# A change to a kernel

A Trainium2 kernel in raw Bass. Each change is traced through the code before it is run; then its result is given, and at the end why.

## The inputs

From the reference program:

~~~python
kernel_name = 'mk_gnn_resnorm_d1_gnn_r8_3713f8'
_drawn_inputs = setup_inputs
def setup_inputs(seed: int=0):
    np.random.seed(seed)
    _w = jnp.asarray
    def _rec_inputs():
        import jax
        import jax.numpy as jnp
        _gk = jax.random.key(seed)
        x = -0.000202 + 1 * jax.random.normal(jax.random.fold_in(_gk, 1), (6250, 128), jnp.float32)
        src = jax.random.randint(jax.random.fold_in(_gk, 2), (200000,), 0, 6250, jnp.int32)
        dst = jnp.minimum((6250 * jax.random.uniform(jax.random.fold_in(_gk, 3), (200000,)) ** 2.0).astype(jnp.int32), 49999)
        _o = jnp.argsort(dst, stable=True)
        src = src[_o]
        dst = dst[_o]
        edge_attr_64 = -7.08334e-05 + 0.999895 * jax.random.normal(jax.random.fold_in(_gk, 11), (200000, 64), jnp.float32)
        return (x, src, dst, edge_attr_64)
    x, src, dst, edge_attr_64 = _rec_inputs()
    def _L0_gnn_setup():
        import jax, jax.numpy as jnp
        import numpy as np
        N = 6250
        E = 75000
        HID = 128
        EDIM = 64
        BN_EPS = 1e-05
        key = jax.random.key(seed)
        ks = jax.random.split(key, 10)
        s = 1.0 / np.sqrt(HID)
        se = 1.0 / np.sqrt(EDIM)
        return {'x': jax.random.normal(ks[0], (N, HID), jnp.float32), 'edge_attr': jax.random.normal(ks[1], (E, EDIM), jnp.float32), 'We': jax.random.uniform(ks[2], (EDIM, HID), jnp.float32, -se, se), 'be': jnp.zeros((HID,), jnp.float32), 'W1': jax.random.uniform(ks[3], (HID, HID), jnp.float32, -s, s), 'b1': jnp.zeros((HID,), jnp.float32), 'W2': jax.random.uniform(ks[4], (HID, HID), jnp.float32, -s, s), 'b2': jnp.zeros((HID,), jnp.float32), 'gamma': jnp.ones((HID,), jnp.float32), 'beta': jnp.zeros((HID,), jnp.float32), 'eps': jnp.zeros((), jnp.float32), 'edge_index': jax.random.randint(ks[5], (2, E), 0, N, jnp.int32)}
    _L0_gnn_all = _L0_gnn_setup()
    _L0_gnn_in = {k: v for k, v in _L0_gnn_all.items() if k in ('We', 'be', 'W1', 'b1', 'W2', 'b2', 'gamma', 'beta', 'eps')}
    del _L0_gnn_all
    return {'x': x, 'src': src, 'dst': dst, 'edge_attr_64': edge_attr_64, 'L0_gnn_We': _L0_gnn_in['We'], 'L0_gnn_be': _L0_gnn_in['be'], 'L0_gnn_W1': _L0_gnn_in['W1'], 'L0_gnn_b1': _L0_gnn_in['b1'], 'L0_gnn_W2': _L0_gnn_in['W2'], 'L0_gnn_b2': _L0_gnn_in['b2'], 'L0_gnn_gamma': _L0_gnn_in['gamma'], 'L0_gnn_beta': _L0_gnn_in['beta'], 'L0_gnn_eps': _L0_gnn_in['eps']}
def setup_inputs(seed=0):
    import zlib
    import numpy as np
    out = dict(_drawn_inputs(seed))
    spreads = {'L0_gnn_be': (0.0, 0.1),
     'L0_gnn_b1': (0.0, 2.0),
     'L0_gnn_b2': (0.0, 2.0),
     'L0_gnn_gamma': (1.0, 0.2),
     'L0_gnn_beta': (0.0, 0.1)}
    factors = {}
    for name, (base, spread) in spreads.items():
        noise = np.random.default_rng([zlib.crc32(name.encode()), seed]).standard_normal(out[name].shape)
        drawn = base * np.exp(spread * noise) if base else spread * noise
        out[name] = jnp.asarray(drawn.astype(out[name].dtype))
    for name, factor in factors.items():
        out[name] = (out[name] * factor).astype(out[name].dtype)
    return out
~~~

## The kernel

This version passes the check below.

~~~python
import concourse.bass as bass
from concourse import mybir
from contextlib import ExitStack
def gine_layer_kernel(
    nc: bass.Bass,
    x: bass.AP,
    xt: bass.AP,
    src_loop: bass.AP,
    src_row: bass.AP,
    src_col: bass.AP,
    dst_tiles: bass.AP,
    dst_last: bass.AP,
    eat: bass.AP,
    we: bass.AP,
    be: bass.AP,
    w1: bass.AP,
    b1: bass.AP,
    w2: bass.AP,
    b2: bass.AP,
    gamma: bass.AP,
    beta: bass.AP,
    eps: bass.AP,
    out: bass.AP,
):
    fp32 = mybir.dt.float32
    i32 = mybir.dt.int32
    bf16 = mybir.dt.bfloat16
    ALU = mybir.AluOpType
    ACT = mybir.ActivationFunctionType
    AX = mybir.AxisListType
    P = 128
    N, HID = x.shape
    EDIM, E = eat.shape
    K = EDIM + 1
    BN_EPS = LN_EPS = 1e-5
    GROUP = 4
    WIN = 64
    SPAN = src_loop.shape[2] // GROUP
    PARTS = 2
    SLOTS = SPAN * PARTS
    TILES = SPAN * GROUP
    ITERS = src_loop.shape[0] // PARTS
    FULL = E // P
    REST = E - FULL * P
    GE = GROUP * P
    LOOPED = ITERS * SLOTS
    LASTT = FULL - LOOPED * GROUP
    GROUPS = LOOPED + 1
    LASTG = LOOPED
    assert 0 <= LASTT < GROUP and REST > 0
    NBLK = -(-N // P)
    GBLK = -(-GROUPS // P)
    START = 1
    PIECE = -(-NBLK // (SPAN - 1))
    PIECES = [(b, min(PIECE, NBLK - b)) for b in range(0, NBLK, PIECE)]
    NQ = len(PIECES)
    AHEAD = 1
    CH = 480
    EARLY = 12
    EARLY_N = EARLY * CH
    TAIL = (N - EARLY_N) // 4 * 2
    CHUNKS = [(c * CH, CH) for c in range(EARLY)] + [(EARLY_N, TAIL), (EARLY_N + TAIL, N - EARLY_N - TAIL)]
    BATCHES = [(0, 4), (4, 12), (16, 12), (28, 12), (40, 9)]
    assert BATCHES[-1][0] + BATCHES[-1][1] == NBLK and SPAN >= 4
    BANK = 512
    WALL = -(-N // BANK)
    SPLIT = [(0, 7), (7, WALL)]
    ctx = ExitStack()
    with ctx:
        def sb(name, shape, dt=fp32):
            return ctx.enter_context(nc.sbuf_tensor(name, shape, dt))
        def sem(name):
            return ctx.enter_context(nc.semaphore(name))
        accT = sb("accT", [HID, N + WIN])
        xT = sb("xT", [HID, N])
        ea = [sb(f"ea{h}", [K, TILES * P]) for h in range(PARTS)]
        xg = sb("xg", [P, SLOTS, GROUP, HID])
        msg = sb("msg", [P, 2, GROUP, HID])
        hot = sb("hot", [P, 2, GROUP, WIN])
        idxb = [sb(f"idxb{h}", [P, TILES], i32) for h in range(PARTS)]
        idx_last = sb("idx_last", [P, GROUP], i32)
        rel = sb("rel", [P, FULL + 1])
        base = sb("base", [P, GROUPS])
        basei = sb("basei", [P, GROUPS], i32)
        over = sb("over", [P, 2])
        overT = sb("overT", [1, 1])
        flag = sb("flag", [1, 2], i32)
        flagf = sb("flagf", [1, 4])
        iota_i = sb("iota_i", [P, WIN], i32)
        ident = sb("ident", [P, P])
        epsc = sb("epsc", [P, 2])
        ones = sb("ones", [P, P])
        wea = sb("wea", [K, HID])
        w1s = sb("w1s", [HID, HID])
        w2s = sb("w2s", [HID, HID])
        par = sb("par", [HID, 5])
        b1s, b2s, gms, bts, eps1 = (par[:, j:j + 1] for j in range(5))
        x3 = sb("x3", [P, NBLK, 3, HID], bf16)
        node = sb("node", [P, NBLK], i32)
        srcb = [sb(f"srcb{h}", [P, P], i32) for h in range(PARTS)]
        sel = sb("sel", [P, 2, PIECE, P], bf16)
        got = sb("got", [P, 3, HID])
        bnst = sb("bnst", [HID, len(CHUNKS), 6])
        bn = sb("bn", [HID, 8])
        lnst = sb("lnst", [P, NBLK, 6])
        ln = sb("ln", [P, 5, NBLK])
        hot_all = sb("hot_all", [P, N])
        iota_all = sb("iota_all", [P, NBLK * HID])
        h2 = hot_all
        y = iota_all[:, :].rearrange("p (b h) -> p b h", h=HID)
        xrow = y
        h1 = iota_all[:, 0:2 * BANK].rearrange("p (k n) -> p k n", k=2)
        dsti = hot_all[:, 0:FULL + 1].bitcast(i32)
        least = hot_all[:, FULL + 1:FULL + 1 + GROUPS]
        leastT = hot_all[:, FULL + 1 + GROUPS:FULL + 1 + GROUPS + GBLK]
        diag = hot_all[:, 2048:2048 + GBLK * P].rearrange("p (b n) -> p b n", n=P)
        assert FULL + 1 + GROUPS + GBLK <= 2048
        g_idx = sb("g_idx", [P, 1], i32)
        g_ea = sb("g_ea", [K, P])
        g_xg = sb("g_xg", [P, HID])
        g_msg = sb("g_msg", [P, HID])
        g_dst = sb("g_dst", [P, 4])
        ps = ctx.enter_context(nc.psum_tensor("ps", [P, 8, BANK], fp32))
        iota = ps[:, 6, 0:WIN]
        nodes = ps[:, 6, WIN:WIN + NBLK]
        def ps_lin(k):
            return ps[:, k, :].rearrange("p (t n) -> p t n", t=GROUP)
        def ps_win(k):
            return ps[:, 2 + k, 0:WIN]
        s_xrow = sem("s_xrow")
        s_part = [sem("s_hi"), sem("s_mid")]
        s_rest = [sem("s_rest"), sem("s_least")]
        s_srcb = [sem(f"s_srcb{h}") for h in range(PARTS)]
        s_sel = sem("s_sel")
        s_got = sem("s_got")
        s_lo = sem("s_lo")
        s_dve = sem("s_dve")
        s_const = sem("s_const")
        s_apart = sem("s_apart")
        s_small = sem("s_small")
        s_dst = sem("s_dst")
        s_xt = sem("s_xt")
        s_ea = [sem(f"s_ea{h}") for h in range(PARTS)]
        s_idx = [sem(f"s_idx{h}") for h in range(PARTS)]
        s_xg = [sem(f"s_xg{g}") for g in range(SLOTS)]
        s_last = sem("s_last")
        s_pro = sem("s_pro")
        s_tr = sem("s_tr")
        s_we = sem("s_we")
        s_x2 = sem("s_x2")
        s_init = sem("s_init")
        s_lin = sem("s_lin")
        s_pre = sem("s_pre")
        s_msg = sem("s_msg")
        s_hot = sem("s_hot")
        s_win = sem("s_win")
        s_acc = sem("s_acc")
        s_flag = sem("s_flag")
        g_const = sem("g_const")
        g_load = sem("g_load")
        g_gat = sem("g_gat")
        g_lin = sem("g_lin")
        g_vec = sem("g_vec")
        g_sum = sem("g_sum")
        s_agg = sem("s_agg")
        s_m1 = [sem("s_m1"), sem("r_m1")]
        s_h1 = [sem("s_h1"), sem("r_h1")]
        s_m2 = [sem("s_m2"), sem("r_m2")]
        s_h2 = [sem("s_h2"), sem("r_h2")]
        s_redone = sem("s_redone")
        s_st = sem("s_st")
        s_bn = sem("s_bn")
        s_sd = sem("s_sd")
        s_relu = sem("s_relu")
        s_z = sem("s_z")
        s_zt = sem("s_zt")
        s_ln = sem("s_ln")
        s_lsd = sem("s_lsd")
        s_y = [sem(f"s_y{n}") for n in range(len(BATCHES))]
        s_out = sem("s_out")
        block = ctx.enter_context(nc.Block())
        def wait_apart(eng, semaphore, value):
            eng.wait_ge(semaphore, value)
            eng.sem_inc(s_apart, 1)
        LAST = [(j, P) for j in range(LASTT)] + [(LASTT, REST)]
        LAST_E0 = LASTG * GE
        def special(i, g):
            return g % SPAN == SPAN - 1 and not (isinstance(i, int) and i < START)
        def span(i, g):
            return (i - START) * PARTS + g // SPAN
        def picks(i, g):
            return g % SPAN if g % SPAN < NQ and not (isinstance(i, int) and i < START) else None
        def gathered(i, g):
            if special(i, g):
                return i * (16 * (GROUP - 1)) + 16 * (GROUP - 1 + START)
            return (i + 1) * (16 * GROUP)
        def before(i, g):
            if special(i, g):
                return i * (16 * (GROUP - 1)) + 16 * START
            return i * (16 * GROUP)
        def run(eng, iteration, between=None):
            for i in range(START + 1):
                iteration(i)
            with eng.Fori(START + 1, ITERS - AHEAD) as i:
                iteration(i)
            held = between() if between else None
            for i in range(ITERS - AHEAD, ITERS):
                iteration(i)
            return held
        def flags(eng):
            eng.wait_ge(s_flag, 2)
            return (eng.value_load(flag[0:1, 0:1], min_val=0, max_val=1),
                    eng.value_load(flag[0:1, 1:2], min_val=0, max_val=1))
        def early(i, g):
            if not isinstance(i, int) or i < ITERS - AHEAD:
                return []
            at = (i - (ITERS - AHEAD)) * SLOTS + g
            return [c for c in range(EARLY) if c * (AHEAD * SLOTS) // EARLY == at]
        def bank1(c):
            return 4 if c < EARLY else 4 + c % 2
        def bank2(c):
            return 5 if c < EARLY else 6 + c % 2
        def shared(n):
            return (0, 4, 4, 4, 5)[n]
        def zt(b, rows):
            return ps[0:rows, b // 4 % 8, b % 4 * P:(b % 4 + 1) * P]
        @block.sync
        def _(sp):
            def load_part(i, h):
                sp.dma_start(idxb[h][:, :], src_loop[PARTS * i + h]).then_inc(s_idx[h], 16)
                sp.dma_start(ea[h][0:EDIM, :], eat[:, bass.ds((PARTS * i + h) * (TILES * P), TILES * P)])\
                  .then_inc(s_ea[h], 16)
            sp.dma_start(idxb[0][:, :], src_loop[0]).then_inc(s_idx[0], 16)
            sp.dma_start(dsti[:, 0:FULL], dst_tiles).then_inc(s_dst, 16)
            sp.dma_start(dsti[0:REST, FULL:FULL + 1], dst_last).then_inc(s_dst, 16)
            sp.dma_start(ea[0][0:EDIM, :], eat[:, 0:TILES * P]).then_inc(s_ea[0], 16)
            load_part(0, 1)
            for j, r in LAST:
                e0 = LAST_E0 + j * P
                sp.dma_start(idx_last[0:r, j:j + 1], src_col[e0:e0 + r, :]).then_inc(s_last, 16)
            def load_srcb(i, h):
                tile = (i * PARTS + h) * TILES + (TILES - 1)
                sp.dma_start(srcb[h][:, :], src_row[:, bass.ds(tile * P, P)].partition_broadcast(P))\
                  .then_inc(s_srcb[h], 16)
            def iteration(i):
                if isinstance(i, int) and i == 0:
                    return
                for h in range(PARTS):
                    for g in range(h * SPAN, (h + 1) * SPAN):
                        wait_apart(sp, s_xg[g], before(i, g))
                    wait_apart(sp, s_lin, (i - 1) * SLOTS + (h + 1) * SPAN)
                    load_part(i, h)
                    if not isinstance(i, int) or i > START:
                        wait_apart(sp, s_sel, (span(i - 1, h * SPAN) + 1) * NQ)
                    load_srcb(i, h)
            run(sp, iteration)
            sp.wait_ge(s_lin, (ITERS - 1) * SLOTS + SPAN)
            sp.dma_start(ea[0][0:EDIM, 0:E - LAST_E0], eat[:, LAST_E0:E]).then_inc(s_ea[0], 16)
            sp.wait_ge(s_flag, 1)
            many = sp.value_load(flag[0:1, 0:1], min_val=0, max_val=1)
            with sp.If(many > 0):
                def tile(t, r, n):
                    wait_apart(sp, g_sum, n * len(SPLIT))
                    sp.dma_start(g_idx[0:r, :], src_col[bass.ds(t * P, r), :]).then_inc(g_load, 16)
                    sp.dma_start(g_ea[0:EDIM, 0:r], eat[:, bass.ds(t * P, r)]).then_inc(g_load, 16)
                sp.dma_start(g_idx[0:P, :], src_col[0:P, :]).then_inc(g_load, 16)
                sp.dma_start(g_ea[0:EDIM, 0:P], eat[:, 0:P]).then_inc(g_load, 16)
                with sp.Fori(1, FULL) as t:
                    tile(t, P, t)
                tile(FULL, REST, FULL)
            for n, (b0, nb) in enumerate(BATCHES):
                sp.wait_ge(s_y[n], 1 + (shared(n) > 0))
                whole = nb if (b0 + nb) * P <= N else nb - 1
                sp.dma_start(out[b0 * P:(b0 + whole) * P, :].rearrange("(b p) h -> p b h", p=P),
                             y[:, b0:b0 + whole, :]).then_inc(s_out, 16)
                if whole < nb:
                    rows = N - (b0 + whole) * P
                    sp.dma_start(out[(b0 + whole) * P:N, :], y[0:rows, b0 + whole, :]).then_inc(s_out, 16)
            sp.wait_ge(s_out, 16 * (len(BATCHES) + (N % P > 0)))
        @block.gpsimd
        def _(pool):
            pool.memset(ident[:, :], 0.0).then_inc(s_const, 1)
            pool.iota(iota_i[:, :], pattern=[[1, WIN]], base=0, channel_multiplier=0).then_inc(s_const, 1)
            pool.iota(node[:, :], pattern=[[P, NBLK]], base=0, channel_multiplier=1).then_inc(s_const, 1)
            pool.wait_ge(s_const, 3)
            pool.affine_select(out=ident[:, :], in_=ident[:, :], compare_op=ALU.not_equal, fill=1.0,
                               base=0, pattern=[[-1, P]], channel_multiplier=1).then_inc(s_const, 1)
            def gather(slot, j, rows, index, done):
                pool.indirect_dma_start(
                    out=xg[0:rows, slot, j, :], out_offset=None, in_=x,
                    in_offset=bass.IndirectOffsetOnAxis(ap=index, axis=0)).then_inc(done, 16)
            def iteration(i):
                for g in range(SLOTS):
                    h, at = divmod(g * GROUP, TILES)
                    if at == 0:
                        wait_apart(pool, s_idx[h], (i + 1) * 16)
                    if not isinstance(i, int) or i:
                        wait_apart(pool, s_pre, (i - 1) * SLOTS + g + 1)
                    for j in range(GROUP - special(i, g)):
                        gather(g, j, P, idxb[h][:, at + j:at + j + 1], s_xg[g])
            run(pool, iteration)
            pool.wait_ge(s_last, 16 * len(LAST))
            pool.wait_ge(s_pre, (ITERS - 1) * SLOTS + 1)
            for j, r in LAST:
                gather(0, j, r, idx_last[0:r, j:j + 1], s_xg[0])
            pool.wait_ge(s_flag, 1)
            many = pool.value_load(flag[0:1, 0:1], min_val=0, max_val=1)
            with pool.If(many > 0):
                pool.wait_ge(s_h2[0], EARLY)
                pool.iota(iota_all[:, 0:N].bitcast(i32), pattern=[[1, N]], base=0, channel_multiplier=0)\
                    .then_inc(g_const, 1)
                def tile(r, n):
                    wait_apart(pool, g_load, (n + 1) * 32)
                    pool.indirect_dma_start(
                        out=g_xg[0:r, :], out_offset=None, in_=x,
                        in_offset=bass.IndirectOffsetOnAxis(ap=g_idx[0:r, :], axis=0)).then_inc(g_gat, 16)
                with pool.Fori(0, FULL) as t:
                    tile(P, t)
                tile(REST, FULL)
            pool.nop()
        @block.scalar
        def _(act):
            act.wait_ge(s_pro, 1)
            act.activation(epsc[:, 1:2], epsc[:, 0:1], ACT.Sqrt)
            act.dma_start(wea[0:EDIM, :], we).then_inc(s_we, 16)
            act.dma_start(wea[EDIM:K, :], be).then_inc(s_we, 16)
            act.dma_start(eps1, eps.partition_broadcast(P)).then_inc(s_we, 16)
            act.dma_start(xT[:, :], xt).then_inc(s_xt, 16)
            for j, v in enumerate((b1, b2, gamma, beta)):
                act.dma_start(par[:, j:j + 1], v).then_inc(s_small, 16)
            act.dma_start(w1s[:, :], w1).then_inc(s_small, 16)
            act.dma_start(w2s[:, :], w2).then_inc(s_small, 16)
            whole = N // P
            act.wait_ge(s_pro, 2)
            act.dma_start(xrow[:, 0:whole, :], x[0:whole * P, :].rearrange("(b p) h -> p b h", p=P))\
               .then_inc(s_xrow, 16)
            act.dma_start(xrow[0:N - whole * P, whole, :], x[whole * P:N, :]).then_inc(s_xrow, 16)
            act.wait_ge(s_xt, 16)
            act.wait_ge(s_pro, 3)
            act.activation(accT[:, 0:N], xT[:, :], ACT.Copy, scale=bn[:, 7:8]).then_inc(s_init, 1)
            act.activation(xT[:, :], xT[:, :], ACT.Copy, scale=2.0).then_inc(s_x2, 1)
            def hidden(c, z):
                act.wait_ge(s_m1[z], c + 1)
                if c >= 2:
                    act.wait_ge(s_m2[z], c - 1)
                w = CHUNKS[c][1]
                act.activation(h1[:, c % 2, 0:w], ps[:, bank1(c), 0:w], ACT.Relu, bias=b1s).then_inc(s_h1[z], 1)
            def second(c, z):
                act.wait_ge(s_m2[z], c + 1)
                c0, w = CHUNKS[c]
                act.activation(h2[:, c0:c0 + w], ps[:, bank2(c), 0:w], ACT.Identity, bias=b2s)\
                   .then_inc(s_h2[z], 1)
            def part(q, which):
                if which:
                    act.wait_ge(s_rest[0], q + 1)
                else:
                    act.wait_ge(s_xrow, 32)
                a, b = PIECES[q][0], sum(PIECES[q])
                act.activation(x3[:, a:b, which, :], xrow[:, a:b, :], ACT.Copy).then_inc(s_part[which], 1)
            def iteration(i):
                first = isinstance(i, int) and i == 0
                for g in range(SLOTS):
                    n = i * SLOTS + g
                    if special(i, g):
                        act.wait_ge(s_got, span(i, g) * NQ + NQ)
                        act.activation(got[:, 0, :], ps[:, 7, 2 * HID:3 * HID], ACT.Copy).then_inc(s_lo, 1)
                    act.wait_ge(s_pre, n + 1)
                    act.activation(msg[:, g % 2, :, :], msg[:, g % 2, :, :], ACT.Relu).then_inc(s_msg, 1)
                    if isinstance(i, int) and i == START - 1 and g < 2 * NQ:
                        part(g // 2, g % 2)
                    for c in early(i, g):
                        if c == 0:
                            act.wait_ge(s_small, 16 * 6)
                        hidden(c, 0)
                        if c:
                            second(c - 1, 0)
            many, redo = run(act, iteration, lambda: flags(act))
            second(EARLY - 1, 0)
            act.wait_ge(s_pre, LASTG + 1)
            k = LASTG % 2
            act.activation(msg[:, k, 0:LASTT, :], msg[:, k, 0:LASTT, :], ACT.Relu).then_inc(s_msg, 1)
            act.activation(msg[0:REST, k, LASTT, :], msg[0:REST, k, LASTT, :], ACT.Relu).then_inc(s_msg, 1)
            with act.If(redo > 0):
                for c in range(EARLY):
                    hidden(c, 1)
                    second(c, 1)
            for c in range(EARLY, len(CHUNKS)):
                hidden(c, 0)
                if c > EARLY:
                    second(c - 1, 0)
            second(len(CHUNKS) - 1, 0)
            act.wait_ge(s_bn, 1)
            act.activation(bn[:, 3:4], bn[:, 1:2], ACT.Sqrt, bias=epsc[:, 0:1]).then_inc(s_sd, 1)
            act.wait_ge(s_bn, 2)
            def normed(n):
                b0, nb = BATCHES[n]
                a, b = b0 * P, min(N, (b0 + nb) * P)
                act.activation(accT[:, a:b], h2[:, a:b], ACT.Relu, scale=bn[:, 4:5], bias=bn[:, 6:7])\
                   .then_inc(s_relu, 1)
            normed(0)
            normed(1)
            for n, (b0, nb) in enumerate(BATCHES):
                if n + 2 < len(BATCHES):
                    normed(n + 2)
                act.wait_ge(s_ln, 2 * n + 1)
                act.activation(ln[:, 2, b0:b0 + nb], ln[:, 1, b0:b0 + nb], ACT.Sqrt, bias=epsc[:, 0:1],
                               scale=1.0 / HID).then_inc(s_lsd, 1)
                act.wait_ge(s_ln, 2 * n + 2)
                for b in range(b0, b0 + nb - shared(n)):
                    r = min(P, N - b * P)
                    last = act.activation(y[0:r, b, :], zt(b, r), ACT.Identity,
                                          scale=ln[0:r, 3, b:b + 1], bias=ln[0:r, 4, b:b + 1])
                last.then_inc(s_y[n], 1)
        @block.vector
        def _(dve):
            done = [0]
            def step(ins):
                done[0] += 1
                ins.then_inc(s_pro, 1)
                dve.wait_ge(s_pro, done[0])
            step(dve.memset(epsc[:, 0:1], LN_EPS))
            step(dve.memset(xrow[:, NBLK - 1, :], 0.0))
            for h in range(2):
                dve.memset(ea[h][EDIM:K, :], 1.0)
            dve.wait_ge(s_we, 16 * 3)
            step(dve.tensor_scalar_add(bn[:, 7:8], eps1, 1.0))
            dve.memset(accT[:, N:N + WIN], 0.0).then_inc(s_init, 1)
            dve.memset(ones[:, :], 1.0)
            dve.memset(lnst[:, NBLK - 1, :], 0.0)
            dve.memset(leastT[:, :], 0.0)
            dve.wait_ge(s_dst, 32)
            step(dve.memset(least[:, LASTG:GROUPS], float(N)))
            dve.tensor_copy(rel[0:REST, FULL:FULL + 1], dsti[0:REST, FULL:FULL + 1])
            step(dve.tensor_copy(rel[:, 0:FULL], dsti[:, 0:FULL]))
            dve.tensor_reduce(least[:, 0:LOOPED], rel[:, 0:LOOPED * GROUP].rearrange("p (g t) -> p g t", t=GROUP),
                              AX.X, ALU.min)
            if LASTT:
                step(dve.tensor_reduce(least[:, LASTG:GROUPS], rel[:, LOOPED * GROUP:FULL], AX.X, ALU.min))
            step(dve.tensor_tensor(least[0:REST, LASTG:GROUPS], least[0:REST, LASTG:GROUPS],
                                   rel[0:REST, FULL:FULL + 1], ALU.min))
            dve.nop().then_inc(s_tr, 1)
            dve.wait_ge(s_tr, 2)
            for b in range(GBLK):
                w = min(P, GROUPS - b * P)
                last = dve.tensor_reduce(leastT[0:w, b:b + 1], ps[0:w, b, 0:P], AX.X, ALU.min)
            step(last)
            dve.wait_ge(s_const, 4)
            for b in range(GBLK):
                last = dve.tensor_scalar(diag[:, b, :], ident[:, :], leastT[:, b:b + 1], None, ALU.mult)
            last.then_inc(s_tr, 1)
            dve.wait_ge(s_tr, 4)
            step(dve.tensor_copy(base[:, :], ps[:, 4, 0:GROUPS]))
            dve.tensor_copy(basei[:, :], base[:, :])
            dve.tensor_copy(iota, iota_i[:, :])
            dve.tensor_copy(nodes, node[:, :])
            v = rel[:, 0:LOOPED * GROUP].rearrange("p (g t) -> p g t", t=GROUP)
            dve.tensor_tensor(v, v, base[:, 0:LOOPED].unsqueeze(2).to_broadcast([P, LOOPED, GROUP]), ALU.subtract)
            if LASTT:
                dve.tensor_scalar(rel[:, LOOPED * GROUP:FULL], rel[:, LOOPED * GROUP:FULL],
                                  base[:, LASTG:GROUPS], None, ALU.subtract)
            step(dve.tensor_scalar(rel[0:REST, FULL:FULL + 1], rel[0:REST, FULL:FULL + 1],
                                   base[0:REST, LASTG:GROUPS], None, ALU.subtract))
            step(dve.tensor_reduce(over[:, 0:1], rel[:, 0:FULL], AX.X, ALU.max))
            step(dve.tensor_tensor(over[0:REST, 0:1], over[0:REST, 0:1], rel[0:REST, FULL:FULL + 1], ALU.max))
            dve.nop().then_inc(s_tr, 1)
            dve.wait_ge(s_tr, 6)
            step(dve.tensor_reduce(overT[0:1, 0:1], ps[0:1, 5, 0:P], AX.X, ALU.max))
            step(dve.tensor_scalar(flagf[0:1, 0:1], overT[0:1, 0:1], float(WIN), None, ALU.is_ge))
            dve.tensor_copy(flag[0:1, 0:1], flagf[0:1, 0:1]).then_inc(s_flag, 1)
            step(dve.tensor_reduce(flagf[0:1, 1:2], base[0:1, (ITERS - AHEAD) * SLOTS:GROUPS], AX.X, ALU.min))
            step(dve.tensor_scalar(flagf[0:1, 2:3], flagf[0:1, 1:2], float(EARLY_N), None, ALU.is_lt))
            step(dve.tensor_tensor(flagf[0:1, 3:4], flagf[0:1, 2:3], flagf[0:1, 0:1], ALU.max))
            dve.tensor_copy(flag[0:1, 1:2], flagf[0:1, 3:4]).then_inc(s_flag, 1)
            dve.nop().then_inc(s_tr, 1)
            def one_hot(n, k, first):
                if not first:
                    dve.wait_ge(s_win, n - 1)
                t0 = n * GROUP
                dve.tensor_tensor(
                    hot[:, k, :, :],
                    rel[:, bass.ds(t0, GROUP)].unsqueeze(2).to_broadcast([P, GROUP, WIN]),
                    iota.unsqueeze(1).to_broadcast([P, GROUP, WIN]), ALU.is_equal).then_inc(s_hot, 1)
            def add_x(i, g, n, first):
                dve.wait_ge(s_lin, n + 1)
                dve.wait_ge(s_xg[g], gathered(i, g))
                G = GROUP - special(i, g)
                last = dve.tensor_tensor(msg[:, g % 2, 0:G, :], ps_lin(g % 2)[:, 0:G, :], xg[:, g, 0:G, :], ALU.add)
                if G < GROUP:
                    k = span(i, g)
                    dve.wait_ge(s_lo, k + 1)
                    dve.tensor_tensor(got[:, 1, :], ps[:, 7, HID:2 * HID], got[:, 0, :], ALU.add).then_inc(s_dve, 1)
                    dve.wait_ge(s_dve, k * 2 + 1)
                    dve.tensor_tensor(got[:, 2, :], ps[:, 7, 0:HID], got[:, 1, :], ALU.add).then_inc(s_dve, 1)
                    dve.wait_ge(s_dve, k * 2 + 2)
                    last = dve.tensor_tensor(msg[:, g % 2, G, :], ps_lin(g % 2)[:, G, :], got[:, 2, :], ALU.add)
                last.then_inc(s_pre, 1)
            def select(i, g, q):
                h = g // SPAN
                at = span(i, g) * NQ + q
                if q == 0:
                    dve.wait_ge(s_srcb[h], (i - START) * 16 + 16)
                if not isinstance(at, int) or at >= 2:
                    dve.wait_ge(s_got, at - 1)
                b0, nb = PIECES[q]
                dve.tensor_tensor(sel[:, q % 2, 0:nb, :], srcb[h][:, :].unsqueeze(1).to_broadcast([P, nb, P]),
                                  nodes[:, b0:b0 + nb].unsqueeze(2).to_broadcast([P, nb, P]), ALU.is_equal)\
                   .then_inc(s_sel, 1)
            def remains(q, which):
                a, b = PIECES[q][0], sum(PIECES[q])
                dve.wait_ge(s_part[which], q + 1)
                to = xrow[:, a:b, :] if which == 0 else x3[:, a:b, 2, :]
                dve.tensor_tensor(to, xrow[:, a:b, :], x3[:, a:b, which, :], ALU.subtract)\
                   .then_inc(s_rest[which], 1)
            def add_window(n, k, first=False):
                at = dve.value_load(basei[0:1, bass.ds(n, 1)], min_val=0, max_val=N - 1)
                dve.wait_ge(s_win, n + 1)
                if not first:
                    dve.wait_ge(s_acc, n)
                dve.tensor_tensor(accT[:, bass.ds(at, WIN)], accT[:, bass.ds(at, WIN)], ps_win(k), ALU.add)\
                   .then_inc(s_acc, 1)
            def iteration(i):
                first = isinstance(i, int) and i == 0
                for g in range(SLOTS):
                    n = i * SLOTS + g
                    one_hot(n, g % 2, first and g < 2)
                    if picks(i, g) is not None:
                        select(i, g, picks(i, g))
                    add_x(i, g, n, first and g < 2)
                    if not first or g >= 1:
                        if first and g == 1:
                            dve.wait_ge(s_init, 2)
                        add_window(n - 1, (g - 1) % 2, first and g == 1)
                    if isinstance(i, int) and i == START - 1:
                        if g % 2 == 0 and g < 2 * NQ:
                            remains(g // 2, 0)
                        if g % 2 and g >= 3:
                            remains((g - 3) // 2, 1)
                    for c in early(i, g):
                        if c >= 2:
                            stats(c - 2, 0)
            def stats(c, z):
                c0, w = CHUNKS[c]
                dve.wait_ge(s_h2[z], c + 1)
                dve.bn_stats(bnst[:, c, :], h2[:, c0:c0 + w]).then_inc(s_st, 1)
            many, redo = run(dve, iteration, lambda: flags(dve))
            stats(EARLY - 2, 0)
            stats(EARLY - 1, 0)
            n, k = LASTG, LASTG % 2
            dve.wait_ge(s_win, n - 1)
            for j, r in LAST:
                last = dve.tensor_scalar(hot[0:r, k, j, :], iota[0:r, :], rel[0:r, LOOPED * GROUP + j:LOOPED * GROUP + j + 1],
                                         None, ALU.is_equal)
            last.then_inc(s_hot, 1)
            dve.wait_ge(s_lin, n + 1)
            dve.wait_ge(s_xg[0], gathered(ITERS - 1, 0) + 16 * len(LAST))
            for j, r in LAST:
                last = dve.tensor_tensor(msg[0:r, k, j, :], ps_lin(k)[0:r, j, :], xg[0:r, 0, j, :], ALU.add)
            last.then_inc(s_pre, 1)
            add_window(n - 1, (n - 1) % 2)
            add_window(n, k)
            dve.wait_ge(s_acc, GROUPS)
            with dve.If(many > 0):
                dve.memset(g_ea[EDIM:K, :], 1.0).then_inc(g_const, 1)
                dve.wait_ge(g_const, 2)
                dve.tensor_copy(iota_all[:, 0:N], iota_all[:, 0:N].bitcast(i32)).then_inc(g_const, 1)
                dve.wait_ge(g_const, 3)
                STEPS = 8
                def tile(t, g, r, n):
                    def wait(k):
                        dve.wait_ge(g_vec, n * STEPS + k)
                    dve.tensor_scalar(g_dst[0:r, 0:1], rel[0:r, bass.ds(t, 1)], float(WIN), None, ALU.is_ge)\
                       .then_inc(g_vec, 1)
                    dve.tensor_scalar(g_dst[0:r, 1:2], rel[0:r, bass.ds(t, 1)], base[0:r, bass.ds(g, 1)], 1.0,
                                      ALU.add, ALU.add).then_inc(g_vec, 1)
                    wait(2)
                    dve.tensor_tensor(g_dst[0:r, 2:3], g_dst[0:r, 0:1], g_dst[0:r, 1:2], ALU.mult).then_inc(g_vec, 1)
                    wait(3)
                    dve.tensor_scalar_add(g_dst[0:r, 3:4], g_dst[0:r, 2:3], -1.0).then_inc(g_vec, 1)
                    wait(4)
                    dve.tensor_scalar(hot_all[0:r, :], iota_all[0:r, 0:N], g_dst[0:r, 3:4], None, ALU.is_equal)
                    dve.wait_ge(g_lin, n + 1)
                    dve.wait_ge(g_gat, (n + 1) * 16)
                    dve.tensor_tensor(g_msg[0:r, :], ps[0:r, 7, 0:HID], g_xg[0:r, :], ALU.add).then_inc(g_vec, 1)
                    wait(5)
                    dve.tensor_scalar_max(g_msg[0:r, :], g_msg[0:r, :], 0.0).then_inc(g_vec, 1)
                    for m, (a, b) in enumerate(SPLIT):
                        dve.wait_ge(g_sum, n * len(SPLIT) + m + 1)
                        c0, c1 = a * BANK, min(N, b * BANK)
                        dve.tensor_tensor(accT[:, c0:c1], accT[:, c0:c1],
                                          ps[:, 0:b - a, :].rearrange("p a n -> p (a n)")[:, 0:c1 - c0], ALU.add)\
                           .then_inc(g_vec, 1)
                    wait(STEPS)
                with dve.Fori(0, LOOPED) as g:
                    for j in range(GROUP):
                        tile(g * GROUP + j, g, P, g * GROUP + j)
                for j, r in LAST:
                    tile(LOOPED * GROUP + j, LASTG, r, LOOPED * GROUP + j)
            dve.nop().then_inc(s_agg, 1)
            with dve.If(redo > 0):
                for c, (c0, w) in enumerate(CHUNKS[0:EARLY]):
                    dve.wait_ge(s_h2[1], c + 1)
                    last = dve.bn_stats(bnst[:, c, :], h2[:, c0:c0 + w])
                last.then_inc(s_redone, 1)
                dve.wait_ge(s_redone, 1)
            for c in range(EARLY, len(CHUNKS)):
                stats(c, 0)
            dve.wait_ge(s_st, len(CHUNKS))
            done[0] = len(CHUNKS)
            def stat(ins):
                done[0] += 1
                ins.then_inc(s_st, 1)
                dve.wait_ge(s_st, done[0])
            dve.bn_aggr(bn[:, 0:2], bnst[:, :, :].rearrange("p a b -> p (a b)")).then_inc(s_bn, 1)
            dve.wait_ge(s_bn, 1)
            dve.wait_ge(s_sd, 1)
            stat(dve.reciprocal(bn[:, 5:6], bn[:, 3:4]))
            stat(dve.tensor_tensor(bn[:, 4:5], bn[:, 5:6], gms, ALU.mult))
            stat(dve.tensor_tensor(bn[:, 2:3], bn[:, 4:5], bn[:, 0:1], ALU.mult))
            dve.tensor_tensor(bn[:, 6:7], bts, bn[:, 2:3], ALU.subtract).then_inc(s_bn, 1)
            for n, (b0, nb) in enumerate(BATCHES):
                dve.wait_ge(s_zt, n + 1)
                for b in range(b0, b0 + nb):
                    r = min(P, N - b * P)
                    last = dve.bn_stats(lnst[0:r, b, :], zt(b, r))
                stat(last)
                me, qe, mo, qo = (lnst[:, b0:b0 + nb, j] for j in (1, 2, 4, 5))
                m, v, u, w = (ln[:, j, b0:b0 + nb] for j in (0, 1, 3, 4))
                dve.tensor_tensor(u, me, mo, ALU.subtract)
                dve.tensor_tensor(m, me, mo, ALU.add)
                stat(dve.tensor_tensor(v, qe, qo, ALU.add))
                stat(dve.scalar_tensor_tensor(out=u, in0=u, scalar=HID / 4.0, in1=u, op0=ALU.mult, op1=ALU.mult))
                dve.tensor_tensor(v, v, u, ALU.add).then_inc(s_ln, 1)
                dve.wait_ge(s_lsd, n + 1)
                stat(dve.reciprocal(u, ln[:, 2, b0:b0 + nb]))
                dve.scalar_tensor_tensor(out=w, in0=m, scalar=-0.5, in1=u, op0=ALU.mult, op1=ALU.mult)\
                   .then_inc(s_ln, 1)
                if shared(n):
                    dve.wait_ge(s_ln, 2 * n + 2)
                for b in range(b0 + nb - shared(n), b0 + nb):
                    r = min(P, N - b * P)
                    last = dve.tensor_scalar(y[0:r, b, :], zt(b, r), ln[0:r, 3, b:b + 1], ln[0:r, 4, b:b + 1],
                                             ALU.mult, ALU.add)
                if shared(n):
                    last.then_inc(s_y[n], 1)
        @block.tensor
        def _(pe):
            pe.wait_ge(s_const, 4)
            pe.wait_ge(s_tr, 1)
            for b in range(GBLK):
                w = min(P, GROUPS - b * P)
                last = pe.transpose(ps[0:w, b, 0:P], least[:, b * P:b * P + w], ident[:, :])
            last.then_inc(s_tr, 1)
            pe.wait_ge(s_tr, 3)
            for b in range(GBLK):
                w = min(P, GROUPS - b * P)
                last = pe.matmul(ps[:, 4, b * P:b * P + w], ones[:, :], diag[:, b, 0:w], start=True, stop=True)
            last.then_inc(s_tr, 1)
            pe.wait_ge(s_tr, 5)
            pe.transpose(ps[0:1, 5, 0:P], over[:, 0:1], ident[:, :]).then_inc(s_tr, 1)
            pe.wait_ge(s_we, 16 * 3)
            pe.wait_ge(s_tr, 7)
            def linear(h, at, k, tiles):
                for j, r in tiles:
                    last = pe.matmul(ps_lin(k)[0:r, j, :], ea[h][:, (at + j) * P:(at + j) * P + r], wea[:, :],
                                     start=True, stop=True)
                last.then_inc(s_lin, 1)
            def window(k, tiles):
                for j, r in tiles:
                    last = pe.matmul(ps_win(k), msg[0:r, k, j, :], hot[0:r, k, j, :],
                                     start=(j == 0), stop=(j == len(tiles) - 1))
                last.then_inc(s_win, 1)
            ALL = [(j, P) for j in range(GROUP)]
            def window_of(n, k, first):
                pe.wait_ge(s_msg, n + 1)
                pe.wait_ge(s_hot, n + 1)
                if not first:
                    pe.wait_ge(s_acc, n - 1)
                window(k, ALL)
            def gather(i, g, q):
                pe.wait_ge(s_sel, span(i, g) * NQ + (q + 1))
                if q == 0:
                    pe.wait_ge(s_rest[1], NQ)
                    pe.wait_ge(s_pre, i * SLOTS + g)
                b0, nb = PIECES[q]
                for b in range(nb):
                    last = pe.matmul(ps[:, 7, 0:3 * HID], sel[:, q % 2, b, :],
                                     x3[:, b0 + b, :, :].rearrange("p a h -> p (a h)"),
                                     start=(b0 + b == 0), stop=(b0 + b == NBLK - 1))
                last.then_inc(s_got, 1)
            def iteration(i):
                first = isinstance(i, int) and i == 0
                for g in range(SLOTS):
                    n = i * SLOTS + g
                    h, at = divmod(g * GROUP, TILES)
                    if at == 0:
                        pe.wait_ge(s_ea[h], (i + 1) * 16)
                    if not first or g >= 2:
                        pe.wait_ge(s_pre, n - 1)
                    linear(h, at, g % 2, ALL)
                    if not first or g >= 1:
                        window_of(n - 1, (g - 1) % 2, first and g < 3)
                    if picks(i, g) is not None:
                        gather(i, g, picks(i, g))
                    for c in early(i, g):
                        if c == 0:
                            pe.wait_ge(s_small, 16 * 6)
                            pe.wait_ge(s_acc, (ITERS - AHEAD) * SLOTS)
                        first_product(c, 0)
                        if c:
                            second_product(c - 1, 0)
            def first_product(c, z):
                c0, w = CHUNKS[c]
                if c:
                    pe.wait_ge(s_h1[z], min(c, EARLY))
                pe.matmul(ps[:, bank1(c), 0:w], w1s[:, :], accT[:, c0:c0 + w], start=True, stop=True)\
                  .then_inc(s_m1[z], 1)
            def second_product(c, z):
                w = CHUNKS[c][1]
                pe.wait_ge(s_h1[z], c + 1)
                if c:
                    pe.wait_ge(s_h2[z], min(c, EARLY))
                pe.matmul(ps[:, bank2(c), 0:w], w2s[:, :], h1[:, c % 2, 0:w], start=True, stop=True)\
                  .then_inc(s_m2[z], 1)
            many, redo = run(pe, iteration, lambda: flags(pe))
            second_product(EARLY - 1, 0)
            pe.wait_ge(s_ea[0], (ITERS + 1) * 16)
            pe.wait_ge(s_pre, LASTG - 1)
            linear(0, 0, LASTG % 2, LAST)
            window_of(LASTG - 1, (LASTG - 1) % 2, False)
            pe.wait_ge(s_msg, LASTG + 2)
            pe.wait_ge(s_hot, LASTG + 1)
            pe.wait_ge(s_acc, LASTG - 1)
            window(LASTG % 2, LAST)
            with pe.If(many > 0):
                pe.wait_ge(g_const, 3)
                pe.wait_ge(s_h2[0], EARLY)
                STEPS = 8
                def tile(r, n, first):
                    pe.wait_ge(g_load, (n + 1) * 32)
                    if not first:
                        pe.wait_ge(g_vec, n * STEPS)
                    pe.matmul(ps[0:r, 7, 0:HID], g_ea[:, 0:r], wea[:, :], start=True, stop=True).then_inc(g_lin, 1)
                    pe.wait_ge(g_vec, n * STEPS + 6)
                    for m, (a, b) in enumerate(SPLIT):
                        if m:
                            pe.wait_ge(g_vec, n * STEPS + 6 + m)
                        for q in range(a, b):
                            w = min(BANK, N - q * BANK)
                            last = pe.matmul(ps[:, q - a, 0:w], g_msg[0:r, :], hot_all[0:r, q * BANK:q * BANK + w],
                                             start=True, stop=True)
                        last.then_inc(g_sum, 1)
                tile(P, 0, True)
                with pe.Fori(1, FULL) as t:
                    tile(P, t, False)
                tile(REST, FULL, False)
            pe.wait_ge(s_agg, 1)
            pe.wait_ge(s_h2[0], EARLY)
            with pe.If(redo > 0):
                pe.wait_ge(s_h2[0], EARLY)
                for c in range(EARLY):
                    first_product(c, 1)
                    second_product(c, 1)
                pe.wait_ge(s_h2[1], EARLY)
            for c in range(EARLY, len(CHUNKS)):
                first_product(c, 0)
                if c > EARLY:
                    second_product(c - 1, 0)
            second_product(len(CHUNKS) - 1, 0)
            def rows(n, second):
                b0, nb = BATCHES[n]
                for b in range(b0, b0 + nb):
                    r = min(P, N - b * P)
                    of = accT if second else xT
                    last = pe.matmul(zt(b, r), of[:, b * P:b * P + r], ident[:, :], is_transpose=True,
                                     start=not second and b % 4 == 0,
                                     stop=second and (b % 4 == 3 or b == NBLK - 1))
                return last
            def x_rows(n):
                b0, nb = BATCHES[n]
                for m, (c0, cb) in enumerate(BATCHES):
                    if (c0 + cb - 1) // 4 >= b0 // 4 - 8 and c0 // 4 <= (b0 + nb - 1) // 4 - 8:
                        pe.wait_ge(s_y[m], 1 + (shared(m) > 0))
                rows(n, False)
            pe.wait_ge(s_x2, 1)
            x_rows(0)
            x_rows(1)
            pe.wait_ge(s_h2[0], len(CHUNKS))
            for n in range(len(BATCHES)):
                pe.wait_ge(s_relu, n + 1)
                rows(n, True).then_inc(s_zt, 1)
                if n + 2 < len(BATCHES):
                    x_rows(n + 2)
def kernel(**inputs):
    import numpy as _np
    import concourse.bacc as _bacc
    from concourse import mybir as _mybir
    from concourse.bass_utils import run_bass_kernel_spmd as _run
    P, TILES, PARTS = 128, 20, 2
    a = {k: _np.asarray(v) for k, v in inputs.items()}
    x, src, dst, ea = a["x"], a["src"], a["dst"], a["edge_attr_64"]
    E = src.shape[0]
    full = E // P
    spans = full // (PARTS * TILES) * PARTS
    col = lambda v: v.reshape(-1, 1)
    data = {
        "x": x,
        "xt": x.T,
        "src_loop": src[:spans * TILES * P].reshape(spans, TILES, P).transpose(0, 2, 1),
        "src_row": src.reshape(1, -1),
        "src_col": col(src),
        "dst_tiles": dst[:full * P].reshape(full, P).T,
        "dst_last": col(dst[full * P:]),
        "eat": ea.T,
        "we": a["L0_gnn_We"],
        "be": a["L0_gnn_be"].reshape(1, -1),
        "w1": a["L0_gnn_W1"],
        "b1": col(a["L0_gnn_b1"]),
        "w2": a["L0_gnn_W2"],
        "b2": col(a["L0_gnn_b2"]),
        "gamma": col(a["L0_gnn_gamma"]),
        "beta": col(a["L0_gnn_beta"]),
        "eps": a["L0_gnn_eps"].reshape(1, 1),
    }
    nc = _bacc.Bacc("TRN2", target_bir_lowering=False, num_devices=1)
    arrays, args = {}, []
    for name, v in data.items():
        v = _np.ascontiguousarray(v)
        arrays[f"in_{name}"] = v
        args.append(nc.dram_tensor(f"in_{name}", v.shape, _mybir.dt.from_np(v.dtype), kind="ExternalInput").ap())
    args.append(nc.dram_tensor("out", x.shape, _mybir.dt.float32, kind="ExternalOutput").ap())
    gine_layer_kernel(nc, *args)
    r = _run(nc, [arrays], core_ids=[0])
    return r.results[0]["out"]
~~~

## The check

Each version is built for the chip and then run in the instruction-level simulator with its race detector on. The run must end, and the outputs must be finite and agree with the reference within bounds. A version can fail by a data race, a semaphore race, a deadlock, NaN or inf, wrong values, a read of memory that it has not written, or a refusal by the build. The simulator fills memory that was never written with NaN and refuses most reads of bytes that still belong to an earlier tile.

## Change 1, to the kernel above

~~~diff
--- before.py
+++ after.py
@@ -60,7 +60,7 @@
     EARLY_N = EARLY * CH
     TAIL = (N - EARLY_N) // 4 * 2
     CHUNKS = [(c * CH, CH) for c in range(EARLY)] + [(EARLY_N, TAIL), (EARLY_N + TAIL, N - EARLY_N - TAIL)]
-    BATCHES = [(0, 4), (4, 12), (16, 12), (28, 12), (40, 9)]
+    BATCHES = [(0, 4), (4, 8), (12, 8), (20, 8), (28, 8), (36, 8), (44, 5)]
     assert BATCHES[-1][0] + BATCHES[-1][1] == NBLK and SPAN >= 4
     BANK = 512
     WALL = -(-N // BANK)
@@ -184,17 +184,21 @@
             eng.sem_inc(s_apart, 1)
         LAST = [(j, P) for j in range(LASTT)] + [(LASTT, REST)]
         LAST_E0 = LASTG * GE
+        def spans(i):
+            return not isinstance(i, int) or START <= i < ITERS - AHEAD
         def special(i, g):
-            return g % SPAN == SPAN - 1 and not (isinstance(i, int) and i < START)
+            return g % SPAN == SPAN - 1 and spans(i)
         def span(i, g):
             return (i - START) * PARTS + g // SPAN
-        def picks(i, g):
-            return g % SPAN if g % SPAN < NQ and not (isinstance(i, int) and i < START) else None
         def gathered(i, g):
             if special(i, g):
                 return i * (16 * (GROUP - 1)) + 16 * (GROUP - 1 + START)
+            if g % SPAN == SPAN - 1 and i >= START:
+                return (i + 1) * (16 * GROUP) - 16 * (ITERS - AHEAD - START)
             return (i + 1) * (16 * GROUP)
         def before(i, g):
+            if isinstance(i, int):
+                return gathered(i - 1, g)
             if special(i, g):
                 return i * (16 * (GROUP - 1)) + 16 * START
             return i * (16 * GROUP)
@@ -216,12 +220,13 @@
                 return []
             at = (i - (ITERS - AHEAD)) * SLOTS + g
             return [c for c in range(EARLY) if c * (AHEAD * SLOTS) // EARLY == at]
+        LATE = (ITERS - AHEAD) * SLOTS - 2
         def bank1(c):
             return 4 if c < EARLY else 4 + c % 2
         def bank2(c):
             return 5 if c < EARLY else 6 + c % 2
         def shared(n):
-            return (0, 4, 4, 4, 5)[n]
+            return (0, 4, 0, 4, 0, 4, 1)[n]
         def zt(b, rows):
             return ps[0:rows, b // 4 % 8, b % 4 * P:(b % 4 + 1) * P]
         @block.sync
@@ -250,9 +255,10 @@
                         wait_apart(sp, s_xg[g], before(i, g))
                     wait_apart(sp, s_lin, (i - 1) * SLOTS + (h + 1) * SPAN)
                     load_part(i, h)
-                    if not isinstance(i, int) or i > START:
-                        wait_apart(sp, s_sel, (span(i - 1, h * SPAN) + 1) * NQ)
-                    load_srcb(i, h)
+                    if spans(i):
+                        if not isinstance(i, int) or i > START:
+                            wait_apart(sp, s_sel, (span(i - 1, h * SPAN) + 1) * NQ)
+                        load_srcb(i, h)
             run(sp, iteration)
             sp.wait_ge(s_lin, (ITERS - 1) * SLOTS + SPAN)
             sp.dma_start(ea[0][0:EDIM, 0:E - LAST_E0], eat[:, LAST_E0:E]).then_inc(s_ea[0], 16)
@@ -467,7 +473,7 @@
             step(dve.tensor_reduce(overT[0:1, 0:1], ps[0:1, 5, 0:P], AX.X, ALU.max))
             step(dve.tensor_scalar(flagf[0:1, 0:1], overT[0:1, 0:1], float(WIN), None, ALU.is_ge))
             dve.tensor_copy(flag[0:1, 0:1], flagf[0:1, 0:1]).then_inc(s_flag, 1)
-            step(dve.tensor_reduce(flagf[0:1, 1:2], base[0:1, (ITERS - AHEAD) * SLOTS:GROUPS], AX.X, ALU.min))
+            step(dve.tensor_reduce(flagf[0:1, 1:2], base[0:1, LATE:GROUPS], AX.X, ALU.min))
             step(dve.tensor_scalar(flagf[0:1, 2:3], flagf[0:1, 1:2], float(EARLY_N), None, ALU.is_lt))
             step(dve.tensor_tensor(flagf[0:1, 3:4], flagf[0:1, 2:3], flagf[0:1, 0:1], ALU.max))
             dve.tensor_copy(flag[0:1, 1:2], flagf[0:1, 3:4]).then_inc(s_flag, 1)
@@ -494,7 +500,10 @@
                     dve.wait_ge(s_dve, k * 2 + 2)
                     last = dve.tensor_tensor(msg[:, g % 2, G, :], ps_lin(g % 2)[:, G, :], got[:, 2, :], ALU.add)
                 last.then_inc(s_pre, 1)
-            def select(i, g, q):
+            def select(i, g):
+                q = g % SPAN
+                if q >= NQ or not spans(i):
+                    return
                 h = g // SPAN
                 at = span(i, g) * NQ + q
                 if q == 0:
@@ -523,13 +532,15 @@
                 for g in range(SLOTS):
                     n = i * SLOTS + g
                     one_hot(n, g % 2, first and g < 2)
-                    if picks(i, g) is not None:
-                        select(i, g, picks(i, g))
+                    if g + 1 < SLOTS:
+                        select(i, g + 1)
+                    else:
+                        select(i + 1, 0)
                     add_x(i, g, n, first and g < 2)
-                    if not first or g >= 1:
-                        if first and g == 1:
+                    if not first or g >= 2:
+                        if first and g == 2:
                             dve.wait_ge(s_init, 2)
-                        add_window(n - 1, (g - 1) % 2, first and g == 1)
+                        add_window(n - 2, g % 2, first and g == 2)
                     if isinstance(i, int) and i == START - 1:
                         if g % 2 == 0 and g < 2 * NQ:
                             remains(g // 2, 0)
@@ -556,7 +567,8 @@
             for j, r in LAST:
                 last = dve.tensor_tensor(msg[0:r, k, j, :], ps_lin(k)[0:r, j, :], xg[0:r, 0, j, :], ALU.add)
             last.then_inc(s_pre, 1)
-            add_window(n - 1, (n - 1) % 2)
+            add_window(n - 2, k)
+            add_window(n - 1, 1 - k)
             add_window(n, k)
             dve.wait_ge(s_acc, GROUPS)
             with dve.If(many > 0):
@@ -697,14 +709,14 @@
                     if not first or g >= 2:
                         pe.wait_ge(s_pre, n - 1)
                     linear(h, at, g % 2, ALL)
+                    if spans(i) and g % SPAN < NQ:
+                        gather(i, g, g % SPAN)
                     if not first or g >= 1:
                         window_of(n - 1, (g - 1) % 2, first and g < 3)
-                    if picks(i, g) is not None:
-                        gather(i, g, picks(i, g))
                     for c in early(i, g):
                         if c == 0:
                             pe.wait_ge(s_small, 16 * 6)
-                            pe.wait_ge(s_acc, (ITERS - AHEAD) * SLOTS)
+                            pe.wait_ge(s_acc, LATE)
                         first_product(c, 0)
                         if c:
                             second_product(c - 1, 0)
@@ -782,14 +794,15 @@
                         pe.wait_ge(s_y[m], 1 + (shared(m) > 0))
                 rows(n, False)
             pe.wait_ge(s_x2, 1)
-            x_rows(0)
-            x_rows(1)
+            LEAD = 3
+            for n in range(LEAD):
+                x_rows(n)
             pe.wait_ge(s_h2[0], len(CHUNKS))
             for n in range(len(BATCHES)):
                 pe.wait_ge(s_relu, n + 1)
                 rows(n, True).then_inc(s_zt, 1)
-                if n + 2 < len(BATCHES):
-                    x_rows(n + 2)
+                if n + LEAD < len(BATCHES):
+                    x_rows(n + LEAD)
 def kernel(**inputs):
     import numpy as _np
     import concourse.bacc as _bacc
~~~

### Trace

**Step 1. Hunks in order, with the constants.**
Constants: N=6250, E=200000, FULL=1562, REST=64, SPAN=5, SLOTS=10, ITERS=39, AHEAD=1, START=1, LOOPED=390, LASTT=2, GROUPS=391, NBLK=49, NQ=4.
- `BATCHES` goes from five batches to seven; this touches `s_y`, `s_zt`, `s_ln` and the `zt` banks.
- `spans(i)` is new and `picks` goes. `special`, `gathered` and `before` change the counts on `s_xg`.
- `LATE` = 38·10−2 = 378; `shared` gets seven entries.
- SP issues `load_srcb` only if `spans(i)`; this touches `srcb` and `s_srcb`.
- The `flagf` minimum starts at column `LATE` of `base`.
- `select(i, g)` is issued one slot early: `select(i, g + 1)`, or `select(i + 1, 0)` at g=9. It touches `sel`, `s_sel` and `s_srcb`.
- `add_window` now lags by two groups; the drain adds three windows.
- PE runs `gather` before `window_of`, and its early wait uses `LATE`.
- `x_rows` leads by three batches.

**Step 2. Do the new `s_xg` counts match the gathers issued?**
Slot 4 receives 4 gathers at i=0, 3 at each of i=1..37 and 4 at i=38, which is 119 gathers, or 1904. The new branch at i=38 gives 39·64 − 16·37 = 1904.
`before(38, 4)` is `gathered(37, 4)` = 37·48 + 64 = 1840, and the issued total through i=37 is 115·16 = 1840.
`before(1, 4)` is `gathered(0, 4)` = 64. A looped i=2 gives 2·48+16 = 112, which is 7 gathers. The counts agree.

**Step 3. Which values of i count as spanning?**
`return not isinstance(i, int) or START <= i < ITERS - AHEAD` is true for every loop variable and for the ints 1..37. It is false for the ints 0 and 38.
`run` unrolls i=0 and i=1, loops `eng.Fori(START + 1, ITERS - AHEAD)`, which is 2..37, and then unrolls 38. The end is exclusive, since the code next runs `range(ITERS - AHEAD, ITERS)` itself.

**Step 4. How often is `srcb[0]` loaded?**
SP reaches `load_srcb(i, h)` under `if spans(i):`. At i=0 the iteration returns. At i=1 it loads, and the loop loads at 2..37. At the int 38 `spans` is false, so nothing is loaded.
That is 37 loads of each half, and `s_srcb[0]` tops out at 37·16 = 592.

**Step 5. What does the early `select` ask for?**
At g=9 the DVE runs `select(i + 1, 0)`. Its wait is `dve.wait_ge(s_srcb[h], (i - START) * 16 + 16)`, taken at the callee's i.
- Caller i=0 (int): `select(1, 0)` waits for 16. SP's iteration 1 loads after `s_xg` reaches 64 and `s_lin` reaches 5, both met in the first half of iteration 0. It can be met.
- Caller i=1 (int): `select(2, 0)` waits for 32, met by the second load.
- Caller i=20 (loop): the callee's 21 waits for 336, met by load 21.
- Caller i=37 (last loop trip): the argument is the loop variable plus one, not an int. `if q >= NQ or not spans(i): return` therefore does not return. The body traced for the loop is the same on every trip, so this trip runs the select for iteration 38 and waits for 37·16+16 = 608.

**Step 6. Can anything else raise `s_srcb[0]` to 608?**
The only increment is in `load_srcb`, and its only caller is guarded as in Step 4. The int guard would have stopped `select(38, 0)`, but only if the argument were the int 38, and the loop hands it an expression.
The DVE therefore stops in slot 379 before `add_x(37, 9, 379, …)`. `s_pre` stays at 379.
PE then does `linear` for slot 380, which needs `s_pre` 379. It skips `gather` at int 38 and stops at `window_of(379)`, which needs `s_msg` 380. ACT waits for `s_pre` 380. SP at i=38 passes h=0, then waits in h=1 for `s_lin` 380 and goes on to load ea and idxb. Its later `s_lin` 385 never comes. Nothing frees the DVE.

**Step 7. Does the two-group lag fail before that?**
At slot n the DVE runs `add_window(n - 2, g % 2, …)`, which waits for `s_win` n−1. PE issued that window in its slot n−1.
PE's `window_of(n-1)` waits for `s_acc` n−2, raised when the DVE adds window n−3 in slot n−1. First trip: g=2 adds window 0 with no `s_acc` wait, and g=3 adds window 1 after `s_acc` 1. At n=10 it adds window 8 from bank 2, the bank that `ps_win(0)` names.
`hot` and `msg` reuse is still covered by `dve.wait_ge(s_win, n - 1)`.
The drain adds 388, 389 and 390, and PE's last window waits for `s_acc` 389, raised by 388. The order is sound.

**Step 8. Does the early `select` or the moved `gather` race?**
`sel` halves alternate with q, and `dve.wait_ge(s_got, at - 1)` requires the gather two picks earlier to be complete. SP reloads `srcb[h]` only after `(span(i - 1, h * SPAN) + 1) * NQ` selects.
Bank 7 is overwritten at q=0 only after `pe.wait_ge(s_pre, i * SLOTS + g)`, which covers the DVE reads in the previous special slot and the ACT read before them. No race before the stall.

**Step 9. The early products and the tail, briefly.**
PE's `pe.wait_ge(s_acc, LATE)` needs windows 0..377, and 377 is added in slot 379. The flag's minimum from column 378 covers the later ones.
With `LEAD` 3, batch 2 writes banks 3 and 4 before the `s_h2` wait. Bank 4 was last read by `hidden(12)`, and `second_product(13)` waits for `s_h1` 14, so that read is over.
Batch 4 wraps to bank 0 and waits for `s_y[0]`. Shared batches split on whole banks: 4–7 for ACT and 8–11 for the DVE. The tail is sound but is never reached.

**Step 10. Weighing.**
One fault stands, and it is certain on every schedule: on the loop trip i=37 the DVE waits for `s_srcb[0]` ≥ 608, while SP gives at most 592. The earlier counts and bank reuses closed, so nothing was found that would report first. The forecast is a hang.

Verdict before the run: it deadlocks (chance of passing: 3 in 100).

### Result

The version deadlocked.

~~~text
DeadlockException: Deadlock detected!
simulate(): machine quiescent with 6 timeline(s) still parked — deadlock:
  The program has branches, so an instruction said to be still to come may never run.
  Core 0: DVE is stuck at I-4214 (FusedRegOps, just before kernel.py:514): s_srcb0 (Sem105) is 592 and must be >= 608. Everything found on this core that adds to it has run; SP I-146 (DMACopy, kernel.py:248) is the last in program order.
  Core 0: PE is stuck at I-3649 (EventSemaphore, just before kernel.py:681): s_msg (Sem138) is 379 and must be >= 380. ACT I-997 (Activation, kernel.py:374) adds 1 on each pass of its loop, and ACT is stuck in that loop at I-1051; 21 more instructions would add to it.
  Core 0: SP is stuck at I-215 (DMACopy, kernel.py:264): s_lin (Sem136) is 381 and must be >= 385. PE I-3665 (Matmult, kernel.py:676) would add 1, but comes 12 instructions after I-3649, where PE is stuck; 9 more instructions would add to it.
  Core 0: ACT is stuck at I-1051 (Activation, kernel.py:374): s_pre (Sem137) is 379 and must be >= 380. DVE I-1827 (TensorTensor, kernel.py:493) adds 1 on each pass of its loop, and DVE is stuck in that loop at I-4214; 20 more instructions would add to it.
  Core 0: PL is stuck at I-844 (EventSemaphore, just before kernel.py:295): s_pre (Sem137) is 379 and must be >= 380. DVE I-1827 (TensorTensor, kernel.py:493) adds 1 on each pass of its loop, and DVE is stuck in that loop at I-4214; 20 more instructions would add to it.
~~~

## Trying a fix

Steps 5 and 6 found this fault. The DVE line of the message, `s_srcb0` at 592 against 608, is 37 loads of 16 against 37·16+16, asked for by `select(i + 1, 0)` on loop trip 37. The repair chosen hands `spans` the integer 38, so trip 37 is unrolled in `run`, which also avoids an unused load.

~~~diff
--- before.py
+++ after.py
@@ -206,6 +206,7 @@
             for i in range(START + 1):
                 iteration(i)
-            with eng.Fori(START + 1, ITERS - AHEAD) as i:
+            with eng.Fori(START + 1, ITERS - AHEAD - 1) as i:
                 iteration(i)
+            iteration(ITERS - AHEAD - 1)
             held = between() if between else None
             for i in range(ITERS - AHEAD, ITERS):
~~~

The loop ends at trip 36, whose early select serves 37. The unrolled 37 asks for `select(38, 0)`, which returns at the guard, so 592 suffices. `before(37, 4)` becomes `gathered(36, 4)`, 1792, equal to the looped count. All five engines keep their order. The new risk is more unrolled instructions and offset loads; the hidden risk is the final iteration, the drain and the seven-batch tail, whose counts close on a recount. A pass is likely. Chance of passing: 88 in 100.

The patched version passed the check.

The run confirms that the unrolled trip 37 removes the wait for 608, and that the final iteration, the drain and the seven-batch tail pass in the simulator; the patched version was not run on a chip. It cures the fault and adds no wait. Every part of the change stays. The price is one more unrolled iteration on each of the five engines. `spans` still answers true for any loop expression, so a longer look-ahead would need more peeling.

## Why change 1 failed

A wait can end only if the increments issued reach its count, and a Python guard inside a hardware loop is settled once, when the body is traced, for all trips. Before the change each trip picked only for its own iteration, and SP loaded `srcb` in iteration 38 too. By the code nothing supplies the missing 16, so a chip would hang too (not run); the Trainium skill's page "Debugging Trainium Hangs" names unsatisfiable semaphore waits as a cause.

The trace in hindsight. Steps 3 to 6 decided the case, and the deadlock report bears them out. Recounts agree with 1904 and 1840 on `s_xg` and with `LATE` 378. SP's 381 on `s_lin` is the 380 groups of iterations 0 to 37 plus the `linear` of slot 380.

The patched version keeps the two-group lag, the early select, the moved `gather` and the batch split, so its pass supports Steps 7 to 9 in the simulator, though no run tested those parts singly. Step 6 leaves out Pool, which also waits for `s_pre` 380; that omission changes nothing.

To carry over. When a software-pipelined call such as `select(i + 1, 0)` looks ahead under a guard that tests Python ints, check the last trip of the hardware loop: there the guard sees an expression, so compare its wait with the producer's total.
